# A change to a kernel

A Trainium2 kernel in raw Bass. Each change is traced through the code before it is run; then its result is given, and at the end why.

## The inputs

From the reference program:

~~~python
kernel_name = 'mk_perceiver_d2_seqx_r4_c86b9d'
~~~

The reference program's inputs, by name, type and shape:

~~~text
x: float32 [32, 64, 256]
ctx_768: float32 [32, 256, 192]
mask_BxS2_bk0: bool [32, 256]
L0_xattn_W_q: float32 [256, 512]
L0_xattn_W_k: float32 [192, 512]
L0_xattn_W_v: float32 [192, 512]
L0_xattn_W_o: float32 [512, 256]
L0_xattn_b_o: float32 [256]
L0_attn_wq: float32 [256, 256]
L0_attn_wk_a: float32 [64, 256]
L0_attn_wk_b: float32 [256, 64]
L0_attn_wv_a: float32 [64, 256]
L0_attn_wv_b: float32 [256, 64]
L0_attn_wo: float32 [256, 256]
L0_ffn_weight: float32 [256, 256]
L0_ffn_ln_gamma: float32 [256]
L0_ffn_ln_beta: float32 [256]
L1_xattn_Wq: float32 [256, 256]
L1_xattn_bq: float32 [256]
L1_xattn_Wk: float32 [256, 192]
L1_xattn_bk: float32 [256]
L1_xattn_Wv: float32 [256, 192]
L1_xattn_bv: float32 [256]
L1_xattn_Wo: float32 [256, 256]
L1_xattn_bo: float32 [256]
L1_attn_ln_scale: float32 [256]
L1_attn_ln_bias: float32 [256]
L1_attn_W_hidden: float32 [256, 1024]
L1_attn_b_hidden: float32 [1024]
L1_attn_W_qk: float32 [256, 128]
L1_attn_b_qk: float32 [128]
L1_attn_os_weight: float32 [2, 128]
L1_attn_os_bias: float32 [2, 128]
L1_attn_W_out: float32 [512, 256]
L1_attn_b_out: float32 [256]
L1_ffn_router_w: float32 [160, 256]
L1_ffn_expert_bias: float32 [160]
L1_ffn_w_gate: float32 [160, 128, 256]
L1_ffn_w_down: float32 [160, 256, 128]
L1_ffn_w_gate_shared: float32 [128, 256]
L1_ffn_w_down_shared: float32 [256, 128]
~~~

## The kernel

This version passes the check below. Parts that the changes do not touch are left out, as marked.

~~~python
from contextlib import ExitStack
from math import sqrt
import numpy as np
import concourse.bass as bass
from concourse import mybir
F32 = mybir.dt.float32
I32 = mybir.dt.int32
U32 = mybir.dt.uint32
U8 = mybir.dt.uint8
ALU = mybir.AluOpType
ACT = mybir.ActivationFunctionType
AX = mybir.AxisListType
P = 128
BATCHES, SEQ, DIM = 32, 64, 256
CTX, CDIM = 256, 192
TILES = BATCHES * SEQ // P
H0, D0 = 8, 64
H1, D1 = 16, 16
TOKENS = BATCHES * SEQ
EXPERTS, TOPK, INTER = 160, 8, 128
PAGE = 64
SLOTS = 32
DEEP = SLOTS // 8
PAIRS = TOKENS * TOPK
TURNS = -(-((PAIRS + EXPERTS * (PAGE - 1)) // PAGE) // SLOTS)
PAGES = SLOTS * TURNS
BLOCKS = PAGES // 2
DOUBLES = BLOCKS // 2
UNITS = DOUBLES // 2
AT_SP = 2
ROWS = PAGES * PAGE
CHUNKS = -(-PAGES // P)
PAGE_BITS = 9
NEAR = 4
WIDE = 272
NEG = -3.4028234663852886e38
# ... lines 37 to 50 left out
    "clearing": (84.50, 107.19, 129.01, 149.72, 172.86, 196.87, 220.23, 242.04, 267.16, 289.64, 311.89, 332.60, 355.74, 379.31, 402.89, 424.70),
    "half1": (54.97, 57.84, 58.06, 58.72, 59.38, 60.48, 62.03),
    "project": (59.60, 59.82, 62.47, 62.91, 65.11, 66.21, 66.65, 67.09, 67.97, 69.08),
    "prepare": (68.19, 70.18, 70.40, 73.04, 75.03, 75.25),
    "keys_values": (357.94, 431.75, 436.82, 438.58, 441.45, 442.10, 442.11, 446.96, 461.28, 505.13),
    "contexts": (-117.99, 28.75, 30.08),
    "contexts_out": (29.86, 31.40, 34.26),
}
ORDER2 = {
    "keys_values": (-42.97, 143.67, 151.25, 161.85, 162.60, 166.38, 166.39, 173.20, 177.37, 180.02),
    "stage_c": (114.52, 117.55, 127.77, 129.67, 132.32, 132.70, 137.62, 139.13, 139.89, 142.92, 147.84),
    "scores0": (180.40,),
    "softmax2": (181.53, 186.46, 213.71, 216.36),
    "softmax1": (180.78, 184.94, 191.00, 197.81),
    "softmax0": (179.26, 184.56, 204.63, 209.93),
    "softmax3": (182.29, 193.65, 201.22, 208.41),
    "mix": (189.48, 212.96, 220.53, 223.94, 227.72, 229.61, 231.51, 231.89, 238.70),
    "softmax4": (196.30, 199.71, 218.26, 219.01),
    "scores1": (192.51,),
    "softmax5": (197.43, 205.38, 207.28, 212.20),
    "softmax7": (200.84, 209.55, 214.85, 224.69),
    "softmax6": (205.76, 217.12, 222.04, 228.10),
    "stage_e": (236.81, 253.84, 259.14, 262.55, 270.12, 271.64, 274.29, 275.80, 276.56, 276.94, 278.45, 278.83, 279.21, 281.86, 282.62, 283.37, 284.13, 286.40, 287.92, 288.30, 290.19, 292.84, 293.97, 295.11, 303.44),
    "stage_f": (300.79, 301.55, 302.30, 304.20, 305.71, 307.23, 311.01, 316.69, 320.48, 322.37, 332.59, 339.41, 343.95, 346.60, 352.28, 376.51, 377.64, 388.62, 391.27, 410.58),
    "count_pages": (333.73,),
    "common_in": (963.70, 1108.32, 1171.92, 1185.18, 1357.43, 1441.86, 1506.98, 1604.65),
    "order_pages": (1289.67, 1305.95, 1428.23, 1450.95, 1555.44, 1588.75, 1761.77),
    "common_turn": (1123.84, 1140.50, 1153.75, 1198.05, 1293.83, 1305.19, 1328.28, 1356.68),
    "common_up": (1135.58, 1151.48, 1276.42, 1326.01, 1338.13, 1352.13, 1481.23, 1489.18),
    "common_down": (1189.72, 1215.84, 1371.44, 1418.39, 1491.45, 1532.34, 1620.55, 1625.48),
    "common_out": (1199.18, 1316.55, 1327.15, 1449.43, 1463.44, 1477.83, 1636.08, 1782.97),
}
class Chain:
    def __init__(self, nc, ctx, eng, name):
        self.eng, self.sem, self.n = eng, ctx.enter_context(nc.semaphore(name)), 0
    def link(self, ins):
        self.n += 1
        ins.then_inc(self.sem, 1)
        self.eng.wait_ge(self.sem, self.n)
    def reset(self):
        if self.n:
            self.eng.sem_clear(self.sem)
        self.n = 0
def constants():
    ident = np.eye(P, dtype=np.float32)
    inv = 1.0 / 10000.0 ** (np.arange(0, D1, 2, dtype=np.float32) / D1)
    ang = np.arange(H1, dtype=np.float32)[:, None] * inv[None, :].astype(np.float32)
    rope = np.stack([np.cos(ang), np.sin(ang)]).astype(np.float32).reshape(1, 2 * P)
    return {
        "c_ident": ident, "c_head": (np.arange(P)[:, None] // D1 % 2 == np.arange(2)[None, :]).astype(np.float32), "c_rope": rope,
        "c_half": (np.arange(P)[:, None] // 64 == np.arange(2)[None, :]).astype(np.float32).repeat(D1, axis=1),
        "c_tri": np.triu(np.ones((P, P), np.float32), 1),
        "c_ones": np.ones((P, P), np.float32),
# ... lines 104 to 109 left out
def bc(ap, axis, n):
    shape = list(ap.shape)
    shape[axis] = n
    return ap.broadcast_to(shape)
def phase2_weights(a, sb):
    loads = []
    def const(dst, src):
        loads.append((dst, src))
    def weights(name, rows, cols, p=P):
        w = sb(name, [p, rows // p, cols])
        const(w[:, :, :], a[name].rearrange("(c p) n -> p c n", p=p))
        return w
    def spread(name, n):
        w = sb(name, [P, n])
        const(w[:, :], bc(a[name].rearrange("(a n) -> a n", a=1), 0, P))
        return w
    def column(name, n):
        w = sb(name, [P, n])
        const(w[:, :], a[name])
        return w
    wf = weights("wf", DIM, DIM)
    wqd, wod = weights("wqd", DIM, DIM), weights("wod", DIM, DIM)
# ... lines 132 to 150 left out
    tern = sb("tern", [P, 2, DIM])
    return (tern, wf, wqd, wod, wka, wkb, wva, wvb, bqd, bkd, bvd, bod, lns, lnb, wh, bh, bg, wqk, bqk, osw, osb, wout, bout,
            wgs, wds, wr, be, tri, ones, owner, page, pairs, half), loads
class Turns:
    def __init__(self, nc, sem, name, plan):
        self.name, self.plan = name, plan
        self.sem = {e: sem(f"{name}_{e}") for e in ("pe", "dve", "act", "pool")}
        self.per, self.at = plan.get(name, ({e: 0 for e in self.sem}, {}))
        self.n, self.seen = {}, {}
    def done(self, i, e, ins, event):
        n = self.n.setdefault(i, {k: 0 for k in self.sem})
        n[e] += 1
        assert self.at.get(event, (e, n[e])) == (e, n[e]) and not any(v[e] for k, v in self.n.items() if k > i), (self.name, event, i)
        self.seen[event] = (e, n[e])
        self.plan[self.name] = (n, self.seen)
        ins.then_inc(self.sem[e], 1)
    def wait(self, eng, events, i):
        if i >= 0:
            e, k = max(self.at.get(event, ("pe", 1)) for event in ([events] if isinstance(events, str) else events))
            eng.wait_ge(self.sem[e], i * self.per[e] + k)
def weave(parts, order):
    due = []
    for start, name, part in parts:
        next(part)
        due.append([start + order[name][0], len(due), start, part, 0, order[name]])
    while due:
        due.sort()
        first = due[0]
        if next(first[3], due) is due:
            due.remove(first)
        else:
            first[4] += 1
            first[0] = max(first[0], first[2] + first[5][first[4]])
def later_keys(nc, a, G, D, bank, cT, kT, vv, weights, s_ctx):
    pe, act, sp = nc.tensor, nc.scalar, nc.sync
    wka, wkb, wva, wvb, bkd = weights
    def keys_values(i, banks_free=None):
        z = i % 2
        yield
        G.wait(sp, "v3", i - 2)
        sp.dma_start(cT[z][:, :, :], a["ctx2"][i]).then_inc(s_ctx[z], 16)
        yield
        pe.wait_ge(s_ctx[z], (i // 2 + 1) * 16)
        if i == 0:
            banks_free()
        for m in range(2):
            D.wait(pe, f"e{4 + m}", i - 1)
            pe.matmul(bank[m][:, :], wka[:, 0, m * P:(m + 1) * P], cT[z][:, 0, :], start=True, stop=False)
        yield
        for m in range(2):
            r = slice(64 * m, 64 * m + 64)
            G.done(i, "pe", pe.matmul(bank[m][:, :], wkb[r, 0, m * P:(m + 1) * P], cT[z][r, 1, :], start=False, stop=True), f"k{m}")
        for m in range(2):
            yield
            G.wait(act, f"k{m}", i)
            D.wait(act, "s1", i - 2)
            G.done(i, "act", act.activation(kT[z][:, m, :], bank[m][:, :], ACT.Identity, bias=bkd[:, m:m + 1]), f"k{m}e")
        yield
        for m in range(2):
            D.wait(pe, f"e{6 + m}", i - 1)
        for t in range(2):
            yield
            cols = slice(t * DIM, (t + 1) * DIM)
            for m in range(2):
                q = 2 * m + t
                pe.matmul(bank[2 + m][:, cols], cT[z][:, 0, q * P:(q + 1) * P], wva[:, 0, :], start=True, stop=False)
            for m in range(2):
                q, r = 2 * m + t, slice(64 * m, 64 * m + 64)
                G.done(i, "pe", pe.matmul(bank[2 + m][:, cols], cT[z][r, 1, q * P:(q + 1) * P], wvb[r, 0, :], start=False, stop=True), f"v{q}")
        for m in range(2):
            yield
            G.wait(act, f"v{2 * m + 1}", i)
            D.wait(act, "pv", i - 2)
            G.done(i, "act", act.copy(vv[z][:, 2 * m:2 * m + 2, :], bank[2 + m][:, :].rearrange("p (c n) -> p c n", c=2)), f"v{m}e")
    return keys_values
def phase2(nc, a, turns, keys_values, routes, rings, sem, bank, X, XN, ident, small, dchain, pool_waits, resident, kT, vv, qs, qb, bg2, sc):
    tops, rates, spots, table, xs_d, xf_d = routes
    ex, pT, xw, slot_id, w, xgT, (hidden, h), s_rows, s_table, s_w = rings
    pe, dve, act, pool, sp = nc.tensor, nc.vector, nc.scalar, nc.gpsimd, nc.sync
    ph = ExitStack()
    with ph:
        def sb(name, shape, dt=F32):
            return ph.enter_context(nc.sbuf_tensor(name, shape, dt))
        def pair(name, shape, dt=F32):
            return [sb(f"{name}{z}", shape, dt) for z in range(2)]
        (tern, wf, wqd, wod, wka, wkb, wva, wvb, bqd, bkd, bvd, bod, lns, lnb, wh, bh, bg, wqk, bqk, osw, osb, wout, bout,
         wgs, wds, wr, be, tri, ones, owner, page, pairs, half) = resident
# ... lines 238 to 270 left out
        before = pair("before", [P, EXPERTS])
        more = sb("more", [P, EXPERTS])
        need = sb("need", [P, EXPERTS])
        grown = sb("grown", [P, 2, EXPERTS])
        ends = pair("ends", [P, 1 + EXPERTS])
        room, lift, origin = sb("room", [P, EXPERTS]), sb("lift", [P, EXPERTS]), sb("origin", [P, EXPERTS])
# ... lines 277 to 312 left out
        C, D, E, F, R, G = turns
        V, W, Y = (Count(nc, sem, n) for n in ("common_turn", "common_up", "common_down"))
        def halves(b):
            return b[:, 0:2 * P].rearrange("p (c n) -> p c n", c=2)
        def mean_var(S, i, st, x, name, scale=1.0, shift=1e-5):
            link(dve.bn_stats(st[:, 0:6], x))
            link(dve.bn_aggr(st[:, 6:8], st[:, 0:6]))
            S.done(i, "dve", dve.tensor_scalar(st[:, 8:9], st[:, 7:8], scale, shift, ALU.mult, ALU.add), name)
        def power(st):
            return pool.tensor_tensor(st[:, 9:10], st[:, 8:9], small[:, 0:1], ALU.pow)
        def stage_c(i):
            z = i % 2
# ... lines 325 to 332 left out
            C.wait(dve, "yc", i - 1)
            C.done(i, "dve", dve.tensor_scalar(xqT[:, :, :], halves(bank[4]), sc[:, 5:6], sc[:, 6:7], ALU.min, ALU.max), "xqTe")
            yield
            C.wait(pe, "xqTe", i)
# ... lines 337 to 397 left out
        def softmax(i, u):
# ... lines 399 to 415 left out
            elif u == 0:
                D.wait(pe, "norm", i - 1)
                C.wait(pe, "qx", min(i + 1, TILES - 1))
            else:
                E.wait(pe, "x4", i - 1)
            for q in range(4):
                last = pe.transpose(bk[:, q * P:(q + 1) * P], ex[:, u, q * P:(q + 1) * P], ident[:, :])
            D.done(i, "pe", last, f"pT{u}")
            yield
            eng, en, copy = (dve, "dve", dve.tensor_copy) if u == 6 else (act, "act", act.copy)
            D.wait(eng, f"pT{u}", i)
            D.wait(eng, "pv", i - 1)
            D.done(i, en, copy(pT[:, u, :], bk[:, :]), f"pT{u}e")
        def mix(i):
# ... lines 430 to 453 left out
            for m in range(2):
                for b in range(2):
                    at = (2 * m + b) * P
                    for kc in range(2):
                        q = 2 * b + kc
                        for hp in range(4):
                            u = 4 * m + hp
                            last = pe.matmul(bank[4][32 * hp:32 * hp + 32, at:at + P], vv[z][:, q, 32 * u:32 * u + 32],
                                             pT[:, u, q * P:(q + 1) * P], start=(kc == 0), stop=(kc == 1))
            D.done(i, "pe", last, "pv")
            yield
            D.wait(act, "recT", i)
            D.wait(act, "norm", i - 1)
            D.done(i, "act", act.copy(recT[:, :], bank[5][:, :]), "recTe")
            yield
            D.wait(dve, "pv", i)
            D.wait(dve, "recTe", i)
            D.done(i, "dve", dve.tensor_tensor(both[:, :], bank[4][:, :], recT[:, :], ALU.mult), "norm")
# ... lines 472 to 483 left out
        def stage_e(j):
# ... lines 485 to 591 left out
            E.wait(dve, "av", j)
            E.wait(dve, "yo", j - 1)
            E.done(j, "dve", dve.scalar_tensor_tensor(out=og[:, :], in0=bank[6][:, :], scalar=0.25, in1=gu[:, :, :].rearrange("p c n -> p (c n)"), op0=ALU.mult, op1=ALU.mult), "og")
            yield
            E.wait(pe, "og", j)
            for c in range(4):
                last = pe.matmul(bank[6][:, 0:DIM], og[:, c * P:(c + 1) * P], wout[:, c, :], start=(c == 0), stop=(c == 3))
            E.done(j, "pe", last, "yo")
            yield
            E.wait(dve, "yo", j)
            E.wait(dve, "xbE", j)
            E.done(j, "dve", dve.tensor_tensor(X[:, j, :], bank[6][:, 0:DIM], xbE[:, :], ALU.add), "x5")
# ... lines 604 to 620 left out
            E.done(j, "pool", pool.tensor_copy(xw[z][:, :, DIM:DIM + 1].bitcast(U32).rearrange("p k o -> p (k o)"),
                                               pairs[:, j * TOPK:(j + 1) * TOPK]), "xw")
        def grow(j):
            R.wait(pool, "spot", j)
            R.wait(pool, "ids", j - 1)
            pool.tensor_scalar(grown[:, 0, :], need[:, :], float(PAGE), None, ALU.mult)
            step(pool.tensor_tensor(grown[:, 1, :], more[:, :], fresh[:, 1, :], ALU.mult))
            pool.tensor_tensor(room[:, :], room[:, :], grown[:, 0, :], ALU.add)
            pool.tensor_tensor(lift[:, :], lift[:, :], grown[:, 0, :], ALU.add)
            R.done(j, "pool", pool.tensor_tensor(origin[:, :], origin[:, :], grown[:, 1, :], ALU.add), "grown")
        def stage_f(j):
            z = j % 2
# ... lines 633 to 678 left out
            R.wait(dve, "rank", j)
            R.wait(dve, "grown", j - 1)
            dve.tensor_copy(ends[z][:, 0:1], ends[1 - z][:, EXPERTS:EXPERTS + 1])
            link(dve.tensor_tensor(gap, after, room[:, :], ALU.subtract))
            link(dve.tensor_scalar(more[:, :], gap, 0.0, None, ALU.is_gt))
            link(dve.scalar_tensor_tensor(out=need[:, :], in0=gap, scalar=float(PAGE), in1=more[:, :], op0=ALU.is_gt, op1=ALU.add))
            link(dve.tensor_tensor_scan(ends[z][:, 1:], ones_e[:, :], need[:, :], ends[1 - z][:, EXPERTS:EXPERTS + 1], ALU.mult, ALU.add))
            link(dve.scalar_tensor_tensor(out=fresh[:, 0, :], in0=ends[z][:, 0:EXPERTS], scalar=float(PAGE), in1=lift[:, :], op0=ALU.mult, op1=ALU.subtract))
            dve.tensor_tensor(late[:, :], rank, room[:, :], ALU.is_ge)
            link(dve.tensor_tensor(fresh[:, 1, :], fresh[:, 0, :], origin[:, :], ALU.subtract))
            dve.tensor_tensor(spot[:, 0, :], rank, origin[:, :], ALU.add)
            R.done(j, "dve", dve.tensor_tensor(spot[:, 1, :], late[:, :], fresh[:, 1, :], ALU.mult), "spot")
            yield
            R.wait(dve, "spot", j)
            link(dve.tensor_tensor(spot[:, 0, :], spot[:, 0, :], spot[:, 1, :], ALU.add))
            link(dve.tensor_tensor(spots[:, j, :], spot[:, 0, :], sel[:, :], ALU.mult))
            link(dve.max(tops[:, j, :], spots[:, j, :]))
            if j >= 2:
                dve.wait_ge(s_rows[z], j // 2 * 16 * TOPK)
            R.done(j, "dve", dve.tensor_scalar(slot_id[z][:, :], tops[:, j, :], 1.0, None, ALU.subtract), "ids")
            yield
            if j < TILES - 1:
                grow(j)
            E.wait(pool, "xw", j)
            for k in range(TOPK):
                yield
                R.wait(pool, "ids", j)
                pool.indirect_dma_start(out=xs_d, out_offset=bass.IndirectOffsetOnAxis(ap=slot_id[z][:, k:k + 1], axis=0),
                                        in_=xw[z][:, k, :], in_offset=None, bounds_check=last_row, oob_is_err=False).then_inc(s_rows[z], 16)
            if j == TILES - 1:
                grow(j)
        def count_pages(j):
            yield
            few, many = P * TOPK * j // PAGE, (P * TOPK * (j + 1) + EXPERTS * (PAGE - 1)) // PAGE
            unsure = [c for c in range(CHUNKS) if P * (c + 1) > few and P * c < many]
            for n, c in enumerate(unsure):
                last = dve.scalar_tensor_tensor(out=(late[:, :], spot[:, 0, :])[n % 2], in0=ends[j % 2][:, 1:], scalar=page[:, c:c + 1],
                                                in1=owner[:, :] if j < TILES - 1 else ones_e[:, :], op0=ALU.is_le, op1=ALU.mult, accum_out=counts[:, c, j:j + 1])
                if n % 2 and c < unsure[-1]:
                    link(last)
            R.done(j, "dve", last, "counted")
            R.wait(dve, "counted", j)
        def order_pages():
            ranks, onehot = expert, [buf[:, 0:PAGES] for buf in (th[:, :], hid[:, :], og[:, :], gt[:, :, :].rearrange("p c n -> p (c n)"))]
            numbers, row, junk = recT[:, 0:PAGES], gu[:, :, :].rearrange("p c n -> p (c n)")[:, 0:PAGES], [buf[:, 0:PAGES] for buf in (both[:, :], qk[:, :, :].rearrange("p c n -> p (c n)"))]
            words = [buf.bitcast(I32)[0:1, 0:PAGES] for buf in (recT[:, :], both[:, :], th[:, :])]
            yield
            D.wait(sp, "norm", TILES - 1)
            sp.dma_start(numbers, bc(a["c_pages"], 0, P)).then_inc(s_ids, 16)
            yield
            R.wait(dve, "counted", TILES - 1)
            link(dve.tensor_reduce(keys[:, 0, :], counts[:, :, :], AX.X, ALU.add))
            dve.scalar_tensor_tensor(out=keys[:, 1, :], in0=keys[:, 0, :], scalar=float(1 << PAGE_BITS), in1=page[:, :], op0=ALU.mult, op1=ALU.add).then_inc(s_sort, 1)
            yield
            pe.wait_ge(s_sort, 1)
            R.wait(pe, "spot", TILES - 1)
            for c in range(CHUNKS):
# ... lines 736 to 743 left out
                last = dve.scalar_tensor_tensor(out=junk[c % 2], in0=row, scalar=keys[:, 1, c:c + 1], in1=bc(ones_e[:, 0:1], 1, PAGES), op0=ALU.is_lt, op1=ALU.mult,
                                                accum_out=ranks[:, c:c + 1])
                if c % 2:
                    link(last)
                    for k in (c - 1, c):
                        dve.tensor_scalar(onehot[k], numbers, ranks[:, k:k + 1], None, ALU.is_equal).then_inc(s_sort, 1)
            yield
            for c in range(CHUNKS):
                pe.wait_ge(s_sort, 2 + c)
                last = pe.matmul(bank[7][0:1, 0:PAGES], keys[:, 1, c:c + 1], onehot[c], start=(c == 0), stop=(c == CHUNKS - 1))
            last.then_inc(s_pages, 1)
            yield
            key, owners, same = words
            dve.wait_ge(s_rows[0], 16 * TOPK * TILES // 2)
            by_slot = lambda v: v.rearrange("o (u k t) -> o u k t", u=DEEP, k=8)
            unit_major = lambda v: v.rearrange("o (t u k) -> o u k t", u=DEEP, k=8)
            dve.wait_ge(s_pages, 2)
            link(dve.tensor_copy(key, bank[7][0:1, 0:PAGES]))
            link(dve.tensor_scalar(owners, key, PAGE_BITS, None, ALU.logical_shift_right))
            link(dve.tensor_tensor(same[:, 1:], owners[:, 1:], owners[:, 0:PAGES - 1], ALU.is_equal))
            link(dve.scalar_tensor_tensor(out=same[:, 1:], in0=same[:, 1:], scalar=1000.0, in1=owners[:, 1:], op0=ALU.mult, op1=ALU.add))
            own, old, at_rows = (by_slot(v) for v in (owners, same, key))
            dve.tensor_copy(unit_major(table[0])[:, :, :, 0:1], own[:, :, :, 0:1])
            dve.tensor_copy(unit_major(table[0])[:, :, :, 1:], old[:, :, :, 1:])
            last = dve.tensor_scalar(unit_major(table[1]), at_rows, (1 << PAGE_BITS) - 1, None, ALU.bitwise_and)
            last.then_inc(s_table, 1)
            yield
            sp.wait_ge(s_table, 1)
            E.wait(sp, "yo", TILES - 1)
            D.wait(sp, "pv", TILES - 1)
            load_weights(nc, a, load_numbers(nc, mybir.EngineType.SP, table[0], 0, 8), 0, w, s_w)
        def common_in():
            for n in range(TILES // 2):
                yield
                if n == 0:
                    D.wait(sp, [f"pT{u}" for u in range(8)], TILES - 1)
                V.wait(sp, "pe", n - 3)
                for z in range(2):
                    sp.wait_ge(s_xf[z], (n + 1) * 16)
                sp.dma_start(ex[:, 5 + n % 3, :].rearrange("p (g n) -> p g n", g=2), xf_d.rearrange("(q g p) n -> q p g n", g=2, p=P)[n]).then_inc(s_common[n % 3], 16)
        def common_turn():
            for n in range(TILES // 2):
                yield
                if n == 0:
                    D.wait(pe, [f"e{u}" for u in range(4, 8)], TILES - 1)
                pe.wait_ge(s_common[n % 3], (n // 3 + 1) * 16)
                V.wait(pe, "act", n - 2)
                for z in range(2):
                    for c in range(2):
                        last = pe.transpose(bank[n % 2][:, c * DIM + z * P:c * DIM + (z + 1) * P], ex[:, 5 + n % 3, z * DIM + c * P:z * DIM + (c + 1) * P], ident[:, :])
                V.done("pe", last)
                V.wait(act, "pe", n)
                W.wait(act, "pe", n - 2)
                V.done("act", act.copy(ex[:, n % 2, :], bank[n % 2][:, :]))
        def common_up():
            for n in range(TILES // 2):
                yield
                V.wait(pe, "act", n)
                W.wait(pe, "act", n - 2)
                for c in range(2):
                    last = pe.matmul(bank[2 + n % 2][:, 0:DIM], wgs[:, c, :], ex[:, n % 2, c * DIM:(c + 1) * DIM], start=(c == 0), stop=(c == 1))
                W.done("pe", last)
                W.wait(act, "pe", n)
                Y.wait(act, "pe", n - 2)
                W.done("act", act.activation(ex[:, 4, n % 2 * DIM:n % 2 * DIM + DIM], bank[2 + n % 2][:, 0:DIM], ACT.Silu))
        def common_down():
            for n in range(TILES // 2):
                yield
                if n == 0:
                    D.wait(pe, "norm", TILES - 1)
                    E.wait(pe, ("x4", "x5"), TILES - 1)
                W.wait(pe, "act", n)
                Y.wait(pe, "dve", n - 3)
                for z in range(2):
                    at = n % 2 * DIM + z * P
                    last = pe.matmul(bank[4 + n % 3][:, z * DIM:(z + 1) * DIM], ex[:, 4, at:at + P], wds[:, 0, :], start=True, stop=True)
                Y.done("pe", last)
        def common_out():
            for n in range(TILES // 2):
                yield
                Y.wait(dve, "pe", n)
                Y.done("dve", dve.tensor_tensor(X[:, 2 * n:2 * n + 2, :], bank[4 + n % 3][:, :].rearrange("p (g n) -> p g n", g=2), X[:, 2 * n:2 * n + 2, :], ALU.add))
        parts = [(0.0, p.__name__, p()) for p in (order_pages, common_in, common_turn, common_up, common_down, common_out)]
        for i in range(TILES):
            at = i * PERIOD2
            parts += [(at, f"scores{m}", scores(i, m)) for m in range(2)] + [(at, f"softmax{u}", softmax(i, u)) for u in range(8)]
            if i:
                parts.append((at, "keys_values", keys_values(i)))
            parts += [(at, p.__name__, p(i)) for p in (stage_c, mix, stage_e, stage_f, count_pages)]
        weave(parts, ORDER2)
        dchain.reset()
        pool_waits.reset()
    nc.all_engine_barrier()
class Count:
    def __init__(self, nc, sem, name):
        self.sem = {e: sem(f"{name}_{e}") for e in ("pe", "dve", "act")}
    def done(self, e, ins):
        ins.then_inc(self.sem[e], 1)
    def wait(self, eng, e, b):
        if b >= 0:
            eng.wait_ge(self.sem[e], b + 1)
def load_numbers(nc, engine, words, m, n):
    return nc.values_load_multi_w_load_instructions(words[0:1, 8 * m:8 * m + n], engines=[engine])[1]
def load_weights(nc, a, which, m, w, s_w):
    for k in range(8):
        nc.sync.dma_start(w[m % DEEP * 8 + k], a["wexp"][bass.ds(which[k], 1)].rearrange("a p n -> (a p) n"),
                          bounds_check="skip_entire_dma").then_inc(s_w[m % DEEP], 16)
def experts(nc, a, sem, bank, ident, table, xs_d, y_d, X, tops, rates, spots, wts, spare, rings, dchain, out):
    pe, dve, act, pool, sp = nc.tensor, nc.vector, nc.scalar, nc.gpsimd, nc.sync
    FLIP, DOWN, AHEAD, WEIGHED = 1, 2, 4, 12
    FETCHED, RESULTS, HELD = 16, 6, 2
    ex, pT, xw, slot_id, w, xgT, (hidden, h), s_rows, s_table, s_w = rings
    ph = ExitStack()
    with ph:
        xg = ph.enter_context(nc.sbuf_tensor("xg", [P, FETCHED, 2, WIDE], F32))
        y = ph.enter_context(nc.sbuf_tensor("y", [P, RESULTS, 2, DIM], F32))
        zw = ph.enter_context(nc.sbuf_tensor("zw", [P, TILES, TOPK], F32))
        total = ph.enter_context(nc.sbuf_tensor("total", [P, 4, TILES], F32))
        junk = ph.enter_context(nc.sbuf_tensor("junk", [P, 2, EXPERTS], F32))
        s_g = [sem(f"s_g{z}") for z in range(FETCHED)]
        s_y = [sem(f"s_y{z}") for z in range(RESULTS)]
        s_wts, s_diag = sem("s_wts"), sem("s_diag")
        last_pair = pool.to_reg(PAIRS - 1)
        pages = xs_d.rearrange("(q p) n -> q p n", p=PAGE)
        link = dchain.link
        T, U, V, D = (Count(nc, sem, n) for n in ("turn", "up", "flip", "down"))
        sums = "ddp" * 5 + "p"
        diags = [t for t in range(TILES) if sums[t] == "p"]
        diag = [buf[:, n * P:(n + 1) * P] for buf in spare for n in range(8)]
        def room_for(queue, m):
            for gone in range(2 * m - FETCHED, 2 * m + 2 - FETCHED):
                if gone >= 0:
                    queue.wait_ge(s_y[gone % RESULTS], (gone // RESULTS + 1) * 32)
                    T.wait(queue, "pe", gone)
        def fetch(queue, m, g, half, page):
            queue.dma_start(xg[half * PAGE:(half + 1) * PAGE, (2 * m + g // 2) % FETCHED, g % 2, :], pages[bass.ds(page, 1)].rearrange("a p n -> (a p) n"),
                            bounds_check="skip_entire_dma").then_inc(s_g[m % (FETCHED // 2)], 16)
        def rows_sp(m):
            page = load_numbers(nc, mybir.EngineType.SP, table[1], m, 4)
            room_for(sp, m)
            for k in range(AT_SP):
                fetch(sp, m, k // 2, k % 2, page[k])
        def load(m):
            which = load_numbers(nc, mybir.EngineType.SP, table[0], m, 8)
            D.wait(sp, "pe", 2 * (m - DEEP) + 1)
            load_weights(nc, a, which, m, w, s_w)
        def rows_act(m):
            page = load_numbers(nc, mybir.EngineType.Activation, table[1], m, 8)
            room_for(act, m)
            for k in range(AT_SP, 8):
                fetch(act, m, k // 2, k % 2, page[k])
        def turn(m):
            pe.wait_ge(s_g[m % (FETCHED // 2)], (m // (FETCHED // 2) + 1) * 128)
            for d in (2 * m, 2 * m + 1):
                bk = bank[d % 2]
                T.wait(pe, "dve", d - 2)
                for c in range(2):
                    for g in range(2):
                        last = pe.transpose(bk[:, (2 * c + g) * P:(2 * c + g + 1) * P], xg[:, d % FETCHED, g, c * P:(c + 1) * P], ident[:, :])
                T.done("pe", last)
                T.wait(dve, "pe", d)
                U.wait(dve, "pe", m - HELD)
                T.done("dve", dve.tensor_copy(xgT[d % 4], bk[:, :]))
        def up(m):
            bk = bank[2 + m % 2]
            pe.wait_ge(s_w[m % DEEP], (m // DEEP + 1) * 128)
            T.wait(pe, "dve", 2 * m + 1)
            U.wait(pe, "act", m - 2)
            for g in range(4):
                for c in range(2):
                    for half in range(2):
                        at = (2 * c + g % 2) * P + half * PAGE
                        last = pe.matmul(bk[half * PAGE:(half + 1) * PAGE, g * P:(g + 1) * P], xgT[(2 * m + g // 2) % 4][:, at:at + PAGE],
                                         w[m % DEEP * 8 + 2 * g + half][:, c * P:(c + 1) * P], start=(c == 0), stop=(c == 1))
            U.done("pe", last)
            U.wait(act, "pe", m)
            V.wait(act, "pe", m - HELD)
            U.done("act", act.activation(hidden[m % HELD], bk[:, :], ACT.Silu))
        def flip(m):
            bk = bank[4 + m % 2]
            U.wait(pe, "act", m)
            V.wait(pe, "dve", m - 2)
            for g in range(4):
                last = pe.transpose(bk[:, g * P:(g + 1) * P], hidden[m % HELD][:, g * P:(g + 1) * P], ident[:, :])
            V.done("pe", last)
            V.wait(dve, "pe", m)
            D.wait(dve, "pe", 2 * (m - HELD) + 1)
            V.done("dve", dve.tensor_copy(h[m % HELD], bk[:, :]))
# ... lines 932 to 951 left out
        def weigh(b):
            t, k = divmod(b, WEIGHED)
            if t >= TILES:
                return
            if k == 0:
                link(dve.tensor_scalar(rates[:, t, :], rates[:, t, :], -3.0e38, None, ALU.max))
            if k < TOPK:
                last = dve.scalar_tensor_tensor(out=junk[:, k % 2, :], in0=spots[:, t, :], scalar=tops[:, t, k:k + 1], in1=rates[:, t, :],
                                                op0=ALU.is_equal, op1=ALU.mult, accum_out=zw[:, t, k:k + 1])
                if k % 2:
                    link(last)
                if (t, k) == (TILES - 1, TOPK - 1):
                    link(dve.reciprocal(zw[:, :, :], zw[:, :, :]))
                    link(dve.tensor_reduce(total[:, 0, :], zw[:, :, :], AX.X, ALU.add))
                    link(dve.tensor_scalar(total[:, 1, :], total[:, 0, :], -1.0, 1e-9, ALU.mult, ALU.add))
                    link(dve.reciprocal(total[:, 2, :], total[:, 1, :]))
                    link(dve.tensor_scalar(total[:, 3, :], total[:, 2, :], -2.5, None, ALU.mult))
                    dve.tensor_tensor(wts[:, :, :], zw[:, :, :], bc(total[:, 3, :].rearrange("p (t o) -> p t o", o=1), 2, TOPK),
                                      ALU.mult).then_inc(s_wts, 1)
        def spread(n):
            if n == 0:
                act.wait_ge(s_wts, 1)
                D.wait(act, "pe", DOUBLES - 1)
            t, k = diags[n // TOPK], n % TOPK
            act.activation(diag[n], ident[:, :], ACT.Copy, scale=wts[:, t, k:k + 1]).then_inc(s_diag, 1)
        for z in range(2):
            sp.wait_ge(s_rows[z], 16 * TOPK * TILES // 2)
            act.wait_ge(s_rows[z], 16 * TOPK * TILES // 2)
        for m in range(2):
            rows_act(m)
        for m in range(2):
            rows_sp(m)
        for m in range(1, UNITS):
            load(m)
            if m + 1 < UNITS:
                rows_sp(m + 1)
        for m in range(UNITS + DOWN):
            if m < UNITS:
                turn(m)
            if DOWN <= m:
                down(m - DOWN)
            if FLIP <= m < UNITS + FLIP:
                flip(m - FLIP)
            if m < UNITS:
                up(m)
                for n in range(min(2 * m + 2, m + AHEAD), min(2 * m + 4, m + 1 + AHEAD, UNITS)):
                    rows_act(n)
                for b in range(4 * m, 4 * m + 4):
                    weigh(b)
        g = [xg[:, 4 * z:4 * z + 4, :, :].rearrange("p d g n -> p (d g n)")[:, 0:TOPK * DIM] for z in range(4)]
        g += [buf[:, 4 * z:4 * z + 4, :].rearrange("p u n -> p (u n)") for buf in (ex, pT) for z in range(2)]
        RING = len(g)
        g = [v.rearrange("p (k n) -> p k n", k=TOPK) for v in g]
        s_row, used = s_w, [TURNS * 128] * DEEP + [0] * (RING - DEEP)
        s_sum = [sem(f"s_sum{z}") for z in range(2)]
        s_mix, s_copy, s_late, s_joined = sem("s_mix"), sem("s_copy"), sem("s_late_rows"), sem("s_joined")
        mine = y_d.rearrange("(t p k) n -> t p k n", t=TILES, p=P)
        outs = out.rearrange("(t p) n -> t p n", p=P)
        place = {t: sums[:t].count(sums[t]) for t in range(TILES)}
        for queue in (sp, act):
            for n in range(RESULTS):
                queue.wait_ge(s_y[n], 32 * ((DOUBLES - n - 1) // RESULTS + 1))
        for t in range(TILES):
            gone = t - RING
            if gone >= 0:
                if sums[gone] == "p":
                    sp.wait_ge(s_mix, place[gone] + 1)
                else:
                    sp.wait_ge(s_sum[place[gone] % 2], (place[gone] // 2 + 1) * TOPK)
            queue = act if t < RING and t % 2 else sp
            if t < TILES - 1:
                queue.dma_start(g[t % RING], mine[t]).then_inc(s_row[t % RING], 16)
            else:
                queue.dma_start(g[t % RING][:, 0:TOPK // 2, :], mine[t][:, 0:TOPK // 2, :]).then_inc(s_row[t % RING], 16)
                queue.dma_start(g[t % RING][:, TOPK // 2:TOPK, :], mine[t][:, TOPK // 2:TOPK, :]).then_inc(s_late, 16)
        for n in range(len(diag)):
            spread(n)
        for t in diags:
# ... lines 1030 to 1034 left out
            pe.wait_ge(s_row[t % RING], used[t % RING] + (t // RING + 1) * 16)
            mine_k = TOPK // 2 if t == TILES - 1 else TOPK
            for k in range(mine_k):
                last = pe.matmul(bk[:, 0:DIM], diag[n * TOPK + k], g[t % RING][:, k, :], start=False, stop=(k == mine_k - 1))
            last.then_inc(s_mix, 1)
        pairs = [t for t in range(TILES) if sums[t] == "d"]
        for i in range(0, len(pairs), 2):
            for k in range(TOPK):
                for z in range(2):
                    t = pairs[i + z]
                    if k == 0:
# ... lines 1046 to 1048 left out
                        prev = X[:, t, :]
                    else:
                        dve.wait_ge(s_sum[z], i // 2 * TOPK + k)
                        prev = y[:, z, (k - 1) % 2, :]
                    into = X[:, t, :] if k == TOPK - 1 else y[:, z, k % 2, :]
                    dve.scalar_tensor_tensor(out=into, in0=g[t % RING][:, k, :], scalar=wts[:, t, k:k + 1], in1=prev,
                                             op0=ALU.mult, op1=ALU.add).then_inc(s_sum[z], 1)
# ... lines 1056 to 1066 left out
        for t in range(TILES):
# ... lines 1068 to 1070 left out
            elif sums[t] == "p":
                act.wait_ge(s_mix, n + 1)
                act.copy(X[:, t, :], bank[n % 4][:, 0:DIM]).then_inc(s_copy, 1)
                act.wait_ge(s_copy, n + 1)
            else:
                act.wait_ge(s_sum[n % 2], (n // 2 + 1) * TOPK)
            act.dma_start(outs[t], X[:, t, :]).then_inc(s_out, 16)
        sp.wait_ge(s_out, 16 * TILES)
def phase1_weights(a, sb):
    groups = {"k": [], "q": [], "m": [], "v": [], "o": []}
    def load(group, name, shape, dst, src):
        buf = sb(name, shape)
        groups[group].append((dst(buf), src))
        return buf
    whole = lambda w: w[:, :]
    wka = load("k", "wk0a", [P, 512], whole, a["wk0a"])
# ... lines 1087 to 1105 left out
    rope = load("o", "rope", [P, 2 * P], whole, bc(a["c_rope"], 0, P))
    return (wka, wkb, wq, bo, mk, wva, wvb, wo, wraw, wlb, wla, wos, gam, bet, rope, pTB), groups
def phase1(nc, a, plan, keys_values, sem, bank, X, XN, ident, head, small, dchain, resident, loads, prepared, sc, amaxes, xs_d):
    pe, dve, act, pool, sp = nc.tensor, nc.vector, nc.scalar, nc.gpsimd, nc.sync
    ph = ExitStack()
    with ph:
        def sb(name, shape, dt=F32):
            return ph.enter_context(nc.sbuf_tensor(name, shape, dt))
        def pair(name, shape, dt=F32):
            return [sb(f"{name}{z}", shape, dt) for z in range(2)]
        (wka, wkb, wq, bo, mk, wva, wvb, wo, wraw, wlb, wla, wos, gam, bet, rope, pTB), groups = phase1_weights(a, sb)
        tern, wf, wod = resident[0], resident[1], resident[3]
# ... lines 1118 to 1161 left out
        def fetch(queue, group):
            for dst, src in groups[group]:
                queue.dma_start(dst, src).then_inc(s_group[group], 16)
        def fetched(eng, group):
            eng.wait_ge(s_group[group], 16 * len(groups[group]))
# ... lines 1167 to 1177 left out
        K, Q, A, N, B = (Turns(nc, sem, n, plan) for n in ("K", "Q", "A", "N", "B"))
        def mean_var(S, i, st, x, name, scale=1.0, shift=1e-5):
            link(dve.bn_stats(st[:, 0:6], x))
            link(dve.bn_aggr(st[:, 6:8], st[:, 0:6]))
            S.done(i, "dve", dve.tensor_scalar(st[:, 8:9], st[:, 7:8], scale, shift, ALU.mult, ALU.add), name)
        def power(st):
            return pool.tensor_tensor(st[:, 9:10], st[:, 8:9], small[:, 0:1], ALU.pow)
        def keys(i):
            z = i % 2
# ... lines 1187 to 1215 left out
        def keys_out(i):
            z = i % 2
            for m in range(4):
                yield
                K.wait(act, f"k{m}", i)
                A.wait(act, "s1", i - 2)
                K.done(i, "act", act.copy(kT[z][:, m, :], bank[m][:, :]), f"k{m}e")
        def contexts(i):
# ... lines 1224 to 1231 left out
            for b in range(2):
                if i < TILES - 1:
                    K.wait(pe, f"k{b}e", i + 1)
                else:
                    A.wait(pe, f"t{b}", i)
                for c in range(2):
# ... lines 1238 to 1241 left out
            if i < TILES - 1:
                K.wait(pe, "k2e", i + 1)
            else:
                A.wait(pe, "t2", i)
            for b in range(2):
# ... lines 1247 to 1253 left out
        def contexts_out(i):
            for q in range(3):
                yield
                eng, en, copy = ((act, "act", act.copy), (dve, "dve", dve.tensor_copy))[q % 2]
                N.wait(eng, ("c0", "c1", "cx")[q], i)
                N.wait(eng, "o", i - 1)
                N.done(i, en, copy(cx[:, q, :], bank[q][:, :]), f"c{q}e")
# ... lines 1261 to 1310 left out
        def unit(i, j):
# ... lines 1312 to 1320 left out
            for n in range(2):
                h = 4 * (j // 2) + 2 * n + j % 2
                last = dve.tensor_tensor_reduce(sm[:, j, n, :], bank[j][:, 256 * n:256 * n + 256], mb[:, :], -0.125, -NEG, ALU.add, ALU.min,
                                                nm[:, h:h + 1])
            A.done(i, "dve", last, f"t{j}")
# ... lines 1326 to 1334 left out
            if j == 0:
                Q.wait(pe, "qT", min(i + 1, TILES - 1))
                N.wait(pe, "norm0", i - 1)
            elif j == 1:
                N.wait(pe, "x1", i - 1)
            else:
                A.wait(pe, f"pT{j - 2}e", i)
            for n in range(2):
# ... lines 1343 to 1426 left out
        def latent(i):
# ... lines 1428 to 1489 left out
            B.wait(dve, "v", i)
            B.wait(dve, "pv", i - 1)
            for h in range(2):
                r = slice(64 * h, 64 * h + 64)
# ... lines 1494 to 1496 left out
        def half(i, f):
# ... lines 1498 to 1533 left out
            B.wait(act, f"pT{f}", i)
            B.wait(act, "pv", i - 1)
            B.done(i, "act", act.copy(pTB[:, 4 * f:4 * f + 4, :], bank[6 + f][:, :].rearrange("p (n q) -> p n q", n=4)), f"pT{f}e")
        def project(i):
# ... lines 1538 to 1550 left out
            for m in range(2):
                for b in range(2):
                    for c in range(4):
                        u, n = 4 * m + c, 4 * (c // 2) + 2 * (c % 2) + m
                        last = pe.matmul(bank[6][32 * c:32 * c + 32, P * m + 64 * b:P * m + 64 * b + 64], vx[:, b, u, :],
                                         pTB[:, n, 64 * b:64 * b + 64], start=True, stop=True)
            B.done(i, "pe", last, "pv")
            B.wait(pe, "recx", i)
            for m in range(2):
# ... lines 1560 to 1565 left out
            yield
            B.wait(dve, "pv", i)
            B.wait(dve, "recTe", i)
            B.wait(dve, "yp", i - 1)
# ... lines 1570 to 1590 left out
        def clearing():
            for i in range(TILES):
                yield
                if i == 0:
                    act.wait_ge(s_setup, 5)
                act.dma_start(spaces[i], bc(zeros[:, :].rearrange("p (q m) -> p q m", q=1), 1, ROWS // TOKENS)).then_inc(s_clear, 16)
# ... lines 1597 to 1648 left out
        def banks_free():
            A.wait(pe, "t3", TILES - 1)
            for q in range(3):
                N.wait(pe, f"c{q}e", TILES - 1)
# ... lines 1653 to 1664 left out
def program(nc, a, out, plan):
    ctx = ExitStack()
    with ctx:
        dve, pool = nc.vector, nc.gpsimd
        def sb(name, shape, dt=F32):
            return ctx.enter_context(nc.sbuf_tensor(name, shape, dt))
        bank = [ctx.enter_context(nc.psum_tensor(f"bank{k}", [P, 512], F32)) for k in range(8)]
        def sem(name):
            return ctx.enter_context(nc.semaphore(name))
        X = sb("X", [P, TILES, DIM])
        XN = sb("XN", [P, TILES, DIM])
# ... lines 1676 to 1682 left out
        xs_d = nc.dram_tensor("xs_d", (ROWS, WIDE), F32, kind="Internal").ap()
        xf_d = nc.dram_tensor("xf_d", (TOKENS, DIM), F32, kind="Internal").ap()
        y_d = nc.dram_tensor("y_d", (PAIRS, DIM), F32, kind="Internal").ap()
# ... lines 1686 to 1700 left out
        slot_id = [sb(f"slot_id{z}", [P, TOPK], U32) for z in range(2)]
        table = [buf.bitcast(I32)[0:1, 0:PAGES] for buf in (xw[0][:, :, :].rearrange("p k n -> p (k n)")[:, 512 * 3:], tern[:, :, :].rearrange("p c n -> p (c n)"))]
        wf, wh, wout, wqd, wod = resident[1], resident[14], resident[21], resident[2], resident[3]
        flat = lambda buf: buf.rearrange("p m n -> p (m n)")
# ... lines 1705 to 1710 left out
        hidden, h = ([ex[:, at + z, :] for z in range(2)] for at in (4, 6))
        rings = (ex, pT, xw, slot_id, w, xgT, (hidden, h), [sem(f"s_rows_stored{z}") for z in range(2)], sem("s_table"), [sem(f"s_w{z}") for z in range(8)])
        phase2(nc, a, turns, keys_values, (tops, rates, spots, table, xs_d, xf_d), rings, sem, bank, X, XN, ident, small, dchain, pool_waits, resident,
               kT, vv, *prepared[0:3], sc)
        experts(nc, a, sem, bank, ident, table, xs_d, y_d, X, tops, rates, spots, wts, spare, rings, dchain, out)
def lay_out(i):
    c = np.ascontiguousarray
# ... lines 1718 to 1750 left out
    d.update(constants())
    return d
def kernel(**inputs):
    import concourse.bacc as bacc
    from concourse.bass_utils import run_bass_kernel_spmd
    arrays = lay_out(inputs)
    plan = {}
    for _ in range(2):
        nc = bacc.Bacc("TRN2", target_bir_lowering=False, num_devices=1)
        a = {n: nc.dram_tensor(f"in_{n}", v.shape, mybir.dt.from_np(v.dtype), kind="ExternalInput").ap() for n, v in arrays.items()}
        out = nc.dram_tensor("out", (TOKENS, DIM), F32, kind="ExternalOutput").ap()
        program(nc, a, out, plan)
    r = run_bass_kernel_spmd(nc, [{f"in_{n}": v for n, v in arrays.items()}], core_ids=[0])
    return r.results[0]["out"].reshape(BATCHES, SEQ, DIM)
~~~

## The check

Each version is built for the chip and then run in the instruction-level simulator with its race detector on. The run must end, and the outputs must be finite and agree with the reference within bounds. A version can fail by a data race, a semaphore race, a deadlock, NaN or inf, wrong values, a read of memory that it has not written, or a refusal by the build. The simulator fills memory that was never written with NaN and refuses most reads of bytes that still belong to an earlier tile.

## Change 1, to the kernel above

~~~diff
--- before.py
+++ after.py
@@ -74,7 +74,7 @@
     "stage_f": (300.79, 301.55, 302.30, 304.20, 305.71, 307.23, 311.01, 316.69, 320.48, 322.37, 332.59, 339.41, 343.95, 346.60, 352.28, 376.51, 377.64, 388.62, 391.27, 410.58),
     "count_pages": (333.73,),
     "common_in": (963.70, 1108.32, 1171.92, 1185.18, 1357.43, 1441.86, 1506.98, 1604.65),
-    "order_pages": (1289.67, 1305.95, 1428.23, 1450.95, 1555.44, 1588.75, 1761.77),
+    "order_pages": (1289.67, 1305.95, 1428.23, 1450.95, 1555.44, 1588.75),
     "common_turn": (1123.84, 1140.50, 1153.75, 1198.05, 1293.83, 1305.19, 1328.28, 1356.68),
     "common_up": (1135.58, 1151.48, 1276.42, 1326.01, 1338.13, 1352.13, 1481.23, 1489.18),
     "common_down": (1189.72, 1215.84, 1371.44, 1418.39, 1491.45, 1532.34, 1620.55, 1625.48),
@@ -705,8 +705,6 @@
                 R.wait(pool, "ids", j)
                 pool.indirect_dma_start(out=xs_d, out_offset=bass.IndirectOffsetOnAxis(ap=slot_id[z][:, k:k + 1], axis=0),
                                         in_=xw[z][:, k, :], in_offset=None, bounds_check=last_row, oob_is_err=False).then_inc(s_rows[z], 16)
-            if j == TILES - 1:
-                grow(j)
         def count_pages(j):
             yield
             few, many = P * TOPK * j // PAGE, (P * TOPK * (j + 1) + EXPERTS * (PAGE - 1)) // PAGE
@@ -767,11 +765,7 @@
             dve.tensor_copy(unit_major(table[0])[:, :, :, 1:], old[:, :, :, 1:])
             last = dve.tensor_scalar(unit_major(table[1]), at_rows, (1 << PAGE_BITS) - 1, None, ALU.bitwise_and)
             last.then_inc(s_table, 1)
-            yield
             sp.wait_ge(s_table, 1)
-            E.wait(sp, "yo", TILES - 1)
-            D.wait(sp, "pv", TILES - 1)
-            load_weights(nc, a, load_numbers(nc, mybir.EngineType.SP, table[0], 0, 8), 0, w, s_w)
         def common_in():
             for n in range(TILES // 2):
                 yield
@@ -850,7 +844,7 @@
                           bounds_check="skip_entire_dma").then_inc(s_w[m % DEEP], 16)
 def experts(nc, a, sem, bank, ident, table, xs_d, y_d, X, tops, rates, spots, wts, spare, rings, dchain, out):
     pe, dve, act, pool, sp = nc.tensor, nc.vector, nc.scalar, nc.gpsimd, nc.sync
-    FLIP, DOWN, AHEAD, WEIGHED = 1, 2, 4, 12
+    FLIP, DOWN, AHEAD, WEIGHED, EARLY = 1, 2, 4, 12, 3
     FETCHED, RESULTS, HELD = 16, 6, 2
     ex, pT, xw, slot_id, w, xgT, (hidden, h), s_rows, s_table, s_w = rings
     ph = ExitStack()
@@ -878,10 +872,12 @@
         def fetch(queue, m, g, half, page):
             queue.dma_start(xg[half * PAGE:(half + 1) * PAGE, (2 * m + g // 2) % FETCHED, g % 2, :], pages[bass.ds(page, 1)].rearrange("a p n -> (a p) n"),
                             bounds_check="skip_entire_dma").then_inc(s_g[m % (FETCHED // 2)], 16)
+        def at_sp(m):
+            return 4 if m < EARLY else AT_SP
         def rows_sp(m):
             page = load_numbers(nc, mybir.EngineType.SP, table[1], m, 4)
             room_for(sp, m)
-            for k in range(AT_SP):
+            for k in range(at_sp(m)):
                 fetch(sp, m, k // 2, k % 2, page[k])
         def load(m):
             which = load_numbers(nc, mybir.EngineType.SP, table[0], m, 8)
@@ -890,7 +886,7 @@
         def rows_act(m):
             page = load_numbers(nc, mybir.EngineType.Activation, table[1], m, 8)
             room_for(act, m)
-            for k in range(AT_SP, 8):
+            for k in range(at_sp(m), 8):
                 fetch(act, m, k // 2, k % 2, page[k])
         def turn(m):
             pe.wait_ge(s_g[m % (FETCHED // 2)], (m // (FETCHED // 2) + 1) * 128)
@@ -977,11 +973,10 @@
         for z in range(2):
             sp.wait_ge(s_rows[z], 16 * TOPK * TILES // 2)
             act.wait_ge(s_rows[z], 16 * TOPK * TILES // 2)
-        for m in range(2):
+        for m in range(EARLY):
             rows_act(m)
-        for m in range(2):
-            rows_sp(m)
-        for m in range(1, UNITS):
+        rows_sp(0)
+        for m in range(UNITS):
             load(m)
             if m + 1 < UNITS:
                 rows_sp(m + 1)
@@ -994,7 +989,7 @@
                 flip(m - FLIP)
             if m < UNITS:
                 up(m)
-                for n in range(min(2 * m + 2, m + AHEAD), min(2 * m + 4, m + 1 + AHEAD, UNITS)):
+                for n in range(min(2 * m + EARLY, m + AHEAD), min(2 * m + 2 + EARLY, m + 1 + AHEAD, UNITS)):
                     rows_act(n)
                 for b in range(4 * m, 4 * m + 4):
                     weigh(b)
~~~

### Trace

1. Hunks in order.
 - `ORDER2["order_pages"]` loses its seventh time.
 - `stage_f`: `if j == TILES - 1: grow(j)` goes. It touches `room`, `lift`, `origin`, `grown` and the R pool semaphore.
 - `order_pages`: a `yield`, two SP waits (`yo`, `pv`) and `load_weights(... 0 ...)` go. They touch `w[0..7]` and `s_w[0]`.
 - `EARLY = 3` is added, and `at_sp(m)` gives 4 for m < 3, otherwise 2. It touches `xg` and `s_g`.
 - `rows_sp` and `rows_act` use `at_sp(m)`.
 - Prologue: `rows_act(0..2)`, `rows_sp(0)`, then `load(m)` from m = 0.
 - The in-loop `rows_act` range uses EARLY.

2. Do the yields still match the table? `weave` spends one time per yield. The base list has seven times and the code loses one yield, leaving six. The printed yields are first, counted, spot, the one-hot matmul and the key section. The remaining one lies among left-out lines and is unchanged. The indices agree.

3. Page fetches, m = 0: SP issues k = 0..3 and ACT issues k = 4..7. That is 8 DMAs of 16, so 128 on `s_g[0]`, and `turn(0)` waits for 128. m = 2 does the same on `s_g[2]`. m = 3: SP issues k = 0,1 and ACT issues 2..7, again 128. SP loads four words into `page`, so `page[3]` exists. Both sides use one function, so no k is doubled or lost.

4. Which units does ACT fetch? The sizes are TURNS = 13, PAGES = 416, UNITS = 52. The prologue does 0,1,2. Loop m = 0: `range(min(3,4), min(5,5,52))` gives 3,4. m = 1: `range(5,6)` gives 5. m = 2: 6. m = 20: 24. m = 47: 51. m = 48: `range(51 + 1, 52)` is empty. Every unit comes once.
 `room_for` first waits at unit 8, issued at m = 4. It needs unit 0's transposes and stores. `down(0)` is issued at m = 2, so no cycle appears.

5. SP order is rows 0, load 0, rows 1, load 1, rows 2, up to load 51. `room_for(sp, 8)` follows `load(7)`, and `load(7)` waits for `D` of double 7, the end of unit 3. That unit needs rows and weights 3, issued earlier. `load(0)` waits on index -7, which is no wait. `s_w[0]` gets 128 from unit 0 and `up(0)` waits for 128. Thirteen loads per slot give `TURNS * 128`, matching `used`.

6. Does `load(0)` need the removed SP waits? They guarded the reads of storage under `w` while phase 2 ran. The load now runs after `nc.all_engine_barrier()`, with PE, DVE and ACT past those reads. The table is published by `s_table`, whose SP wait stays, and ACT reads it only past the barrier. The exact storage of `w` is left out, but unit 0 uses the same slots as before. The later load is ordered at least as strongly.

7. The last `grow` has no reader of its own: no tile 16 exists, and `order_pages` uses `counts` and `keys`. Does its absence change anything else? `Turns.done` stores `self.plan[self.name] = (n, self.seen)`, where `n` is the count dict of the tile that called last, tile 15. On the second build `per` is that dict. Tile 15 now lacks the pool increment of `grown`, so `per["pool"]` is one too small.

8. The effect is on `R.wait(dve, "grown", j - 1)`. If `grown` is R's only pool event, the target was (j-1)*1 + 1 and is now (j-1)*0 + 1 = 1. At j = 1 that is right. At j = 2 it passes after `grown(0)`, though `grown(1)` is wanted; at j = 15 it still asks for 1. The asserts do not check `per`, so the build accepts this. The named fence before DVE reads `room`, `lift` and `origin` and rewrites `more`, `need` and `fresh` is void from j = 2.

9. Does anything else order `grow(j-1)` before those DVE operations? `s_rows[z]` reaches only tile j-2. Queue order needs the times. `stage_f` has eight yields in its k loop, times 12 to 19, so `grow` runs at time 11: (j-1)*PERIOD2 + 339.41.
 PERIOD2 is left out but is bounded. `common_turn` waits on PE for tile 15's `e4..e7` at 1123.84. Those need the PE matmuls of `scores1` at 192.51, and these must be queued earlier, giving about 62 or less. `common_down` waiting for `x5` at 1189.72 gives a similar bound. A value near 58 puts `grow(j-1)` at about j*PERIOD2 + 281.

10. Pool then takes later work. `power(st)` is a Pool operation whose result DVE normalisation needs. The part after `x5` in `stage_e(j)` runs around 288 to 303, where `xw` is also made, and `stage_c` of later tiles supplies more `power` calls. DVE reaches the `room` read of tile j near 330. A DVE wait on any Pool compute result (not a DMA's completion) issued after 281 and before 330 also covers `grow(j-1)`. The grow body already relies on this rule, since only its last add increments while `room` and `lift` were written by earlier adds. The Trainium skill's GPSIMD engine reference warns that program order alone is no barrier between cores, but a completion wait is one.

11. The exact lines of that `power` wait are left out (604 to 620, 337 to 397), so the cover is likely rather than shown. A hidden second R pool event would have its waits weakened too; no printed line has one.

12. `pool_waits.reset()` clears after Pool's own waits. The last grow's `step` disappears with its count, so `self.n` and the semaphore agree.

13. Weighing: the fetch and load rearrangement closes by count. The one real damage is the `grown` target frozen at 1, which would show as a data race on `room`, `lift`, `origin` or `need`. The riskiest access is the DVE read of `room` at j >= 2. The line expected to cover it is `power`, a Pool result that DVE waits for after `grow(j-1)` in Pool's queue. The forecast is a narrow pass, with a data race as the alternative.

Verdict before the run: it passes the check (chance of passing: 58 in 100).

### Result

The version failed with a data race.

~~~text
RaceCondition: Single-core race (core 0)
READ(before1) without proper synchronization with prior op WRITE(before1) which is Pool instruction #155, but this READ is only synchronized with Pool instructions through #154.
Prior Instruction I-8369 :  PL TensorTensor wait:S[R_pe]>=1 out=[dt.float32@before1_set:[[160, 128], [1, 160]]] in=[dt.float32@before0_set:[[160, 128], [1, 160]], dt.float32@sel_set:[[160, 128], [1, 160]]] op=AluOpType.add  update:S[R_pool]++1
Current Instruction I-8429 :  PE Matmult wait:S[R_pool]>=2 out=[dt.float32@bank7_set+256:[[512, 128], [1, 160]]] in=[dt.float32@before1_set:[[160, 128], [1, 160]], dt.float32@c_ones_set:[[128, 128], [1, 128]]] start_tensor_calc=True stop_tensor_calc=True tile_size=(128, 128) tile_position=(0, 0)  update:S[R_pe]++1
~~~

## Trying a fix

Step 7 found it, and step 11 named the second pool event: `before1`'s write. With `per["pool"]` at 1, PE's target is 1*1 + 1 = 2, met by `grown(0)`; it should be 1*2 + 1 = 3. Largest per-tile counts repair every target. The early `s_table` wait is mended too.

~~~diff
--- before.py
+++ after.py
@@ -163,5 +163,5 @@
         assert self.at.get(event, (e, n[e])) == (e, n[e]) and not any(v[e] for k, v in self.n.items() if k > i), (self.name, event, i)
         self.seen[event] = (e, n[e])
-        self.plan[self.name] = (n, self.seen)
+        self.plan[self.name] = ({k: max(v[k] for v in self.n.values()) for k in self.sem}, self.seen)
         ins.then_inc(self.sem[e], 1)
     def wait(self, eng, events, i):
@@ -766,5 +766,4 @@
             last = dve.tensor_scalar(unit_major(table[1]), at_rows, (1 << PAGE_BITS) - 1, None, ALU.bitwise_and)
             last.then_inc(s_table, 1)
-            sp.wait_ge(s_table, 1)
         def common_in():
             for n in range(TILES // 2):
@@ -826,4 +825,5 @@
             parts += [(at, p.__name__, p(i)) for p in (stage_c, mix, stage_e, stage_f, count_pages)]
         weave(parts, ORDER2)
+        sp.wait_ge(s_table, 1)
         dchain.reset()
         pool_waits.reset()
~~~

Tile 14 keeps both pool counts, so targets return to the passing version's. A hidden deadlock goes too: SP's `s_table` wait at 1588.75 preceded the last `common_in` at 1604.65, while PE's last `common_turn`, which needs it, precedes the page matmul feeding `s_table`. The wait now follows all `common_in` loads and precedes the barrier. Six yields still match six times. The remaining risk is the moved `load(0)` and left-out lines. Chance of passing: 88 in 100.

The patched version passed the check.

The patched version passes; it was not run on a chip. It cures the fault and gives up no part of the change. Step 11 did not name "the second pool event": it only supposed one and said that no printed line has one. The `s_table` hunk was not run alone, so the deadlock is read from the code and unproven, and its time 1588.75 assumes one yield in left-out lines.

## Why change 1 failed

The deciding rule is the code's own formula in `Turns.wait`, `i * self.per[e] + k`: it holds only if every earlier tile made `per[e]` increments. Before the change tile 15's `grow(j)` kept the last tile's count equal to the others', so the stored dict was right for all. The code line that writes `before1` and the PE wait are left out; the message shows that write's `S[R_pool]++1` and the wait for 2, and the target of 3 is counted from them and from `grown`.

A second rule concerns the table wait, although no run reported it. A wait stands in its engine's queue in the order in which `weave` calls the parts, and holds back all that SP issues later. The seventh time, 1761.77, had kept SP's last wait part behind the last `common_in`; the wait on `s_table` itself must also stay behind it.

The Trainium skill's big-picture page says that engines run in parallel and synchronise only through semaphores, so a chip could read stale `before1` too. That is not run.

The trace in hindsight. Step 7 reached the cause: `self.plan[self.name] = (n, self.seen)` takes tile 15's shortened count. Step 8 went wrong by resting on `grown` as R's only pool event, giving (j-1)*0 + 1. With two events the target is (j-1)*1 + 2, so tile 2 waits for 3 where 4 is right.

Steps 9 to 11 then excused a void wait with a cover never shown: `PERIOD2` was put "near 58" although only an upper bound had been derived, and a DVE wait on `power` was assumed. Step 10 also puts the `room` read near 330; counted back from the end of `stage_f`, its part has the time 322.37. Step 11 raised a hidden second pool event, said that its waits would weaken too, and left that out of the verdict. Step 13 is therefore false where it calls the `grown` target "the one real damage" and expects the race on `room`, `lift`, `origin` or `need`: the reported race is PE's read of `before1`, already in tile 1.

The printed `Turns.wait` already showed it: a smaller `per` lowers the target on that engine for every tile after the first, whichever event it names. A shortfall growing by one per tile should have decided for a data race.

Steps 2 and 6 matched the yields and kept the `s_table` wait, but did not compare its new place in SP's queue with `common_in`. Steps 3 and 4 recount correctly.

To carry over. When wait targets are computed from a per-tile count recorded from the last tile, a special case that removes one increment in that last tile lowers the targets on that engine for every tile after the first. Check all events of that engine, and do not rest a pass on a cover that no line shows. When a yield is removed, also check which queue entries its wait now precedes.
